# A change to a kernel

A Trainium2 kernel in Tile. Each change is traced through the code before it is run; then its result is given, and at the end why.

## The inputs

From the reference program:

~~~python
kernel_name = 'mk_gps_d1_gnn_r16_cd2c35'
~~~

The reference program's inputs, by name, type and shape:

~~~text
x: float32 [625, 1024]
src: int32 [20000]
dst: int32 [20000]
L0_gnn_W_self0: float32 [1024, 1024]
L0_gnn_W_neigh0: float32 [1024, 1024]
L0_gnn_b0: float32 [1024]
L0_gnn_W_self1: float32 [1024, 1024]
L0_gnn_W_neigh1: float32 [1024, 1024]
L0_gnn_b1: float32 [1024]
L0_mix_Wq: float32 [1024, 1024]
L0_mix_Wk: float32 [1024, 1024]
L0_mix_Wv: float32 [1024, 1024]
L0_mix_Wo: float32 [1024, 1024]
L0_mix_bo: float32 [1024]
L0_ffn_router_w: float32 [1024, 8]
L0_ffn_w1: float32 [8, 1024, 1024]
L0_ffn_w2: float32 [8, 1024, 1024]
L0_ffn_shared_gate_up: float32 [1024, 2048]
L0_ffn_shared_down: float32 [1024, 1024]
L0_ffn_shared_gate_w: float32 [1024, 1]
~~~

## The kernel

This version passes the check below. Parts that the changes do not touch are left out, as marked.

~~~python
from contextlib import ExitStack
import concourse.bass as bass
import concourse.tile as tile
from concourse import mybir
from concourse.bass import ds
from concourse._compat import with_exitstack
from concourse.masks import make_identity
F32 = mybir.dt.float32
F32R = mybir.dt.float32r
F16 = mybir.dt.float16
BF16 = mybir.dt.bfloat16
I32 = mybir.dt.int32
U32 = mybir.dt.uint32
AF = mybir.ActivationFunctionType
ALU = mybir.AluOpType
AX = mybir.AxisListType
N = 625
T = 128
NT = -(-N // T)
NP = N + 1
D = 1024
KT = D // 128
XP = NT * T
E = 20000
NG = 10
ET = 125
CH = E // (ET * NG)
EP = E // (2 * ET)
WIN = 128
SPAN = NP + WIN
BITS = 5
HW = 313
RING = 40
NE = 8
CAPS = (224, 224, 224, 160, 160, 160, 128, 128)
WIDE = 6
REG = sum(CAPS)
OVB = 8
ROWS = REG + OVB * 128
SPARE = NT * T - N
ALL = ROWS + -(-2 * SPARE // 32) * 32
TURNED = [(half, 2 * g + u) for g in range(2) for half in range(2) for u in range(2)]
RANKS = (0, 1, 2, 6, 3, 4, 5, 7)
WARM = 34
MORE = 3
PARTS = ((0, 314), (314, 312))
SPARTS = ((0, 3 * T), (3 * T, NP - 3 * T))
LEAD = 30
EPS = 1e-5
MAGIC = 1.5 * 2.0 ** 23
def rows(t):
    return slice(0, min(T, N - t * T))
def cols(t):
    return slice(t * T, min((t + 1) * T, N))
def pieces(t):
    n = min(T, N - t * T)
    m = n // 16 * 16
    return [(slice(t * T + a, t * T + b), slice(a, b)) for a, b in ((0, m), (m, n)) if b > a]
@with_exitstack
def gps_layer(ctx: ExitStack, tc: tile.TileContext, x, src, dst,
# ... lines 61 to 63 left out
    const = ctx.enter_context(tc.tile_pool(name="const", bufs=1))
    big = ctx.enter_context(tc.tile_pool(name="big", bufs=6))
    wts = ctx.enter_context(tc.tile_pool(name="wts", bufs=3))
    tmp = ctx.enter_context(tc.tile_pool(name="tmp", bufs=5))
    small = ctx.enter_context(tc.tile_pool(name="small", bufs=4))
    psum = ctx.enter_context(tc.tile_pool(name="psum", bufs=8, space=bass.MemoryType.PSUM))
    dram = ctx.enter_context(tc.tile_pool(name="dram", bufs=1, space=bass.MemoryType.DRAM))
    def slot_t(name, dt=F32R):
        t = big.tile([128, KT, XP], dt, name=name, tag="big")
        return t
    def slot_n(name, dt=F32):
        t = big.tile([128, NT, D], dt, name=name, tag="big")
        return t
    def bank(name="ps"):
        return psum.tile([128, 512], F32, name=name, tag="ps")
    def split(srcap, hi, lo, eng=None, order=lambda ins: ins):
        return (order(nc.scalar.copy(hi, srcap)), order((eng or nc.vector).tensor_sub(lo, srcap, hi.bitcast(F32))))
    class Stream:
        def __init__(self, ahead, pair=None):
            self.pair, self.one, self.ready = pair, None, []
            self.todo, self.loaded, self.ahead, self.raw = [], 0, ahead, {}
            self.used = 0
            self.stop, self.more = None, None
        def add(self, ap):
            self.todo.append(ap)
        def load(self, upto):
            while self.loaded < min(upto, len(self.todo), self.stop or upto):
                ap = self.todo[self.loaded]
                if callable(ap):
                    ap = self.todo[self.loaded] = ap()
                if self.one is not None:
                    r = self.one
                elif self.more is not None and self.loaded % 2:
                    r = self.more.tile([128, D], F32, name="wmore", tag="wmore", bufs=MORE)
                else:
                    r = wts.tile([128, D], F32, name="wraw", tag="wraw")
                v = r.rearrange("p (a b) -> p a b", b=ap.shape[2])
                dma = nc.sync.dma_start(v, ap)
                if self.loaded < 3:
                    tc.keep_in_program_order(dma)
                self.raw[self.loaded] = r
                self.loaded += 1
        def next(self, eng=None, into=None, **order):
            if self.ready:
                return self.ready.pop(0)
            i = self.used
            self.used += 1
            self.load(max(i + self.ahead, i + 1))
            ap = self.todo[i]
            r = self.raw.pop(i)
            if into is not None:
                hi, lo = into
            elif self.pair is not None:
                hi, lo = self.pair[:, i % 2, 0, :], self.pair[:, i % 2, 1, :]
            else:
                hi = wts.tile([128, D], F32R, name="whi", tag="whi")
                lo = wts.tile([128, D], F32R, name="wlo", tag="wlo")
            split(r, hi, lo, eng, **order)
            b = ap.shape[2]
            return (hi.rearrange("p (a b) -> p a b", b=b), lo.rearrange("p (a b) -> p a b", b=b))
    st = Stream(3)
    def cols_ap(w, o):
        return w.rearrange("(k p) n -> p k n", p=128)[:, :, o * 128:(o + 1) * 128]
    def rows_ap(w, half, u):
        return w.rearrange("(k p) n -> p k n", p=128)[:, 2 * u:2 * u + 2, half * 512:(half + 1) * 512]
    def row_aps(w):
        return [rows_ap(w, half, u) for half in range(2) for u in range(4)]
    def pair_aps(w):
        v = w.rearrange("(k p) n -> p k n", p=128)
        return [v[:, 4 * g:4 * g + 4, q * 256:(q + 1) * 256] for q in range(4) for g in range(2)]
    def add_ws(w, base=0):
        for o in range(KT):
            st.add(cols_ap(w, base + o))
    def add_ts(w):
        for ap in row_aps(w):
            st.add(ap)
# ... lines 140 to 147 left out
    for o in range(KT):
        st.add(cols_ap(sgu, o))
        st.add(cols_ap(sgu, KT + o))
    def turned_aps(w):
        return [rows_ap(w, half, u) for half, u in TURNED]
    turns, turn_v = None, {}
    def ranked(w, aps, r, i):
        if r not in turn_v:
            turn_v[r] = nc.sync.value_load(turns[0:1, r:r + 1], min_val=0, max_val=NE - 1)
        return aps(w[ds(turn_v[r], 1)].rearrange("e k n -> (e k) n"))[i]
    for r in RANKS:
        for w, aps in ((w1, pair_aps), (w2, row_aps)) if r < WIDE else ((w1, row_aps), (w2, turned_aps)):
            for i in range(8):
                st.add(lambda w=w, aps=aps, r=r, i=i: ranked(w, aps, r, i))
    st.stop = len(st.todo)
    add_ts(sdown)
    def ts_half(xh, xl, accs, first=True, last=True, step=None):
# ... lines 165 to 177 left out
    def ws_tile(xh, xl, accs, parts, last=True, w=None, step=None):
        wh, wl = w or st.next()
        for kt in range(KT):
            for (c0, n), ps in zip(parts, accs):
                c = slice(c0, c0 + n)
                s = last and kt == KT - 1
                nc.tensor.matmul(ps[:, :n], wh[:, kt, :], xh[:, kt, c], start=kt == 0, stop=False)
                nc.tensor.matmul(ps[:, :n], wh[:, kt, :], xl[:, kt, c], start=False, stop=False)
                nc.tensor.matmul(ps[:, :n], wl[:, kt, :], xh[:, kt, c], start=False, stop=s)
            if step:
                step()
    at_ctx = ExitStack()
    atp = at_ctx.enter_context(tc.tile_pool(name="atp", bufs=1))
    edge_ctx = ExitStack()
    edgep = edge_ctx.enter_context(tc.tile_pool(name="edgep", bufs=1))
    warm = const.tile([1, 1], F32, name="warm")
    nc.vector.memset(warm, 1.0)
    nc.scalar.activation(warm, warm, AF.Sqrt)
    epst = const.tile([128, 1], F32, name="epst")
    nc.vector.memset(epst, EPS)
    ident = const.tile([128, 128], F32, name="ident")
    make_identity(nc, ident)
    iota = edgep.tile([128, HW], F16, name="iota")
    nc.gpsimd.iota(iota, pattern=[[1, HW]], base=0, channel_multiplier=0,
                   allow_small_or_imprecise_dtypes=True)
    cold = edgep.tile([128, 512], BF16, name="cold")
# ... lines 204 to 207 left out
    mid = edgep.tile([128, 1], F32, name="mid")
    nc.gpsimd.memset(mid, MAGIC)
    def stats(xt, mv, half=None, order=None):
        st6 = half if half is not None else small.tile([128, 2, 6], F32, name="bnst")
        for h in range(2):
            if half is None:
                order(nc.vector.bn_stats(st6[:mv.shape[0], h, :], xt[:, h * 512:(h + 1) * 512]))
        (order or (lambda ins: ins))(nc.vector.bn_aggr(mv, st6[:mv.shape[0]]))
    def inv_std(var, y, z, a, order=lambda ins: ins):
        order(nc.scalar.activation(y, var, AF.Sqrt, bias=epst[:y.shape[0]]))
        order(nc.vector.tensor_scalar(a, var, EPS, None, op0=ALU.add))
        order(nc.vector.reciprocal(y, y))
        order(nc.vector.tensor_mul(z, y, y))
        order(nc.vector.scalar_tensor_tensor(z, z, -0.5, a, op0=ALU.mult, op1=ALU.mult))
        order(nc.vector.scalar_tensor_tensor(y, z, 1.5, y, op0=ALU.add, op1=ALU.mult))
    def normalise(eng, yt, xt, mean, y, z):
        if eng is nc.vector:
            nc.vector.tensor_scalar(yt, xt, mean, y, op0=ALU.subtract, op1=ALU.mult)
        else:
            nc.vector.scalar_tensor_tensor(z, mean, -1.0, y, op0=ALU.mult, op1=ALU.mult)
            nc.scalar.activation(yt, xt, AF.Identity, bias=z, scale=y)
    def by_k(nat):
        return nat.rearrange("p (c k) -> p k c", k=KT)
    def to_t(nat, t, hi, lo, order=None, both={}):
        for g in range(2):
            ps = bank("pst").rearrange("p (a b) -> p a b", b=128)
            for k in range(4):
                kt = 4 * g + k
                tr = nc.tensor.transpose(ps[:, k, rows(t)], nat[:, kt], ident[rows(t), rows(t)])
                if order:
                    order(tr)
            done = split(ps[:, :, rows(t)], hi[:, 4 * g:4 * g + 4, cols(t)], lo[:, 4 * g:4 * g + 4, cols(t)],
                         **both)
        return done
    def pad(*tiles):
        for t in tiles:
            nc.vector.memset(t[:, :, N:NP].bitcast(F32), 0.0)
    def recip(dsttile, a, scratch):
        nc.vector.reciprocal(dsttile, a)
        nc.vector.scalar_tensor_tensor(scratch, dsttile, -1.0, a, op0=ALU.mult, op1=ALU.mult)
        nc.vector.tensor_scalar(scratch, scratch, 2.0, None, op0=ALU.add)
        nc.vector.tensor_mul(dsttile, dsttile, scratch)
    xnh, xnl = slot_t("xnh"), slot_t("xnl")
    pad(xnh, xnl)
    ei = edgep.tile([EP, 2, 2 * ET], I32, name="ei")
    xts = big.tile([128, NT, D], F32, name="xts", tag="big")
    keep = tc.keep_in_program_order
    def load_x(t):
        for r, p in pieces(t):
            keep(nc.sync.dma_start(xts[p, t, :], x[r, :]))
# ... lines 258 to 264 left out
    lnv = const.tile([128, NT, 2], F32, name="lnv")
    nc.vector.memset(lnv, 1.0)
    lnt = const.tile([128, 3, NT], F32, name="lnt")
    def first_stats(t):
        stats(xts[rows(t), t, :], lnv[rows(t), t, :], order=keep)
    def first_scale(a, b):
        inv_std(lnv[:T, a:b, 1], *(lnt[:T, i, a:b] for i in range(3)), order=keep)
        keep(nc.vector.scalar_tensor_tensor(lnt[:T, 1, a:b], lnv[:T, a:b, 0], -1.0, lnt[:T, 0, a:b],
                                            op0=ALU.mult, op1=ALU.mult))
    def first_norm(t, eng):
        p = rows(t)
        y, z = lnt[p, 0, t:t + 1], lnt[p, 1, t:t + 1]
        if eng is nc.vector:
            keep(nc.vector.tensor_scalar(xts[p, t, :], xts[p, t, :], y, z, op0=ALU.mult, op1=ALU.add))
        else:
            keep(nc.scalar.activation(xts[p, t, :], xts[p, t, :], AF.Identity, bias=z, scale=y))
    def first_turn(t):
        return to_t(xts[rows(t), t, :].rearrange("p (k c) -> p k c", c=128), t, xnh, xnl, keep, dict(order=keep))
    edges = edgep.tile([EP, 2, 2 * ET], F32, name="edges")
    edt = edgep.tile([128, 2, 2, NG, CH // 2], F32, name="edt")
    esrc, edst = edt[:ET, 0], edt[:ET, 1]
    first_dst = edgep.tile([128, NG], F32, name="first_dst")
    first_col = edgep.tile([1, NG], I32, name="first_col")
    def turn_edges():
        pse = bank("psed")[:, :4 * EP].rearrange("p (a b) -> p a b", b=EP)
        for i in range(4):
            nc.tensor.transpose(pse[:ET, i, :], edges[:, i // 2, (i % 2) * ET:(i % 2 + 1) * ET], ident[:EP, :EP])
        keep(nc.scalar.copy(edt[:ET].rearrange("p a h g j -> p (a h) (g j)"), pse[:ET]))
        psf = bank("psf")
        nc.tensor.transpose(psf[:, :EP], edges[:, 1, 0:1].to_broadcast([EP, 128]), ident[:EP, :EP])
        keep(nc.scalar.copy(first_dst, psf[:, :EP].rearrange("p (g j) -> p g j", g=NG)[:, :, 0]))
    kbuf = big.tile([128, 4, NP], F32, name="kbuf", tag="big")
    fourth = big.tile([128, 2, D], F32R, name="fourth", tag="big")
    ksum = const.tile([128, KT], F32, name="ksum")
    krs = const.tile([128, KT], F32, name="krs")
    kscr = const.tile([128, KT], F32, name="kscr")
    def keys_back(o):
        ke = kbuf[:, o % 4, :N]
        for t0, n in ((0, NT - 1), (NT - 1, 1)):
            ps = bank("pskt").rearrange("p (a b) -> p a b", b=128)
            p = rows(t0)
            for t in range(n):
                nc.tensor.transpose(ps[p, t, :], ke[:, cols(t0 + t)], ident)
            nc.scalar.copy(knat[p, t0:t0 + n, o * 128:(o + 1) * 128], ps[p, :n, :])
    def keys_exp(o):
        ke = kbuf[:, o % 4, :N]
        mx = small.tile([128, 2], F32, name="mx")
        nc.vector.reduce_max(mx[:, 0:1], ke, axis=AX.X)
        nc.vector.tensor_scalar(mx[:, 1:2], mx[:, 0:1], -1.0, None, op0=ALU.mult)
        nc.scalar.activation(ke, ke, AF.Exp, bias=mx[:, 1:2], accum_out=ksum[:, o:o + 1])
# ... lines 315 to 327 left out
        c, ps = slice(c0, c0 + n), kps[0]
# ... lines 329 to 340 left out
    def keys_steps(n):
        for _ in range(n):
            k = ks[0]
            ks[0] += 1
            if 10 <= k < 4 * KT + 10 and k % 4 == 2:
                keys_exp((k - 10) // 4)
            if 14 <= k < 4 * KT + 14 and k % 4 == 2:
                keys_back((k - 14) // 4)
            if k < 8 * KT:
                keys_step(k)
    def keys_weights(o):
        wks[o] = st.next(into=(fourth[:, 0, :], fourth[:, 1, :]) if o == 3 else None, order=keep)
# ... lines 353 to 382 left out
    field = edgep.tile([128, 2, NG, CH // 2], F32, name="field")
    srow = edgep.tile([128, 2, NG, CH // 2], F32, name="srow")
    unit = edgep.tile([128, 2, NG, CH // 2], I32, name="unit")
# ... lines 386 to 394 left out
    hot = big.tile([128, RING, 2 * WIN], F16, name="hot", tag="big")
    packed = edgep.tile([128, SPAN], F32, name="packed")
    nc.gpsimd.memset(packed, 0.0)
    def one_hot(h, i, g):
        e = (slice(0, ET), i // 8, g, slice(i % 8, i % 8 + 1))
        nc.vector.tensor_scalar(h[:ET, :WIN], iota[:ET, :WIN], edst[e], None, op0=ALU.is_equal)
        return nc.vector.tensor_scalar(h[:ET, WIN:], iota[:ET, :WIN], srow[e], unit[e].bitcast(F32),
                                       op0=ALU.is_equal, op1=ALU.mult)
    pa, made, counted, hots = [None], [0], [0], []
    def one_hots(n):
        for _ in range(n):
            c = made[0]
            if c < NG * CH:
                made[0] += 1
                hots.append(one_hot(hot[:, c % RING, :], c % CH, c // CH))
    def count_group():
        pa[0] = bank("pa")
        for i in range(CH):
            h = hot[:ET, counted[0] % RING, :]
            counted[0] += 1
            nc.tensor.matmul(pa[0][:, :WIN], h[:, WIN:], h[:, :WIN], start=i == 0, stop=i == CH - 1)
    def place_group():
        g = counted[0] // CH - 1
        with tc.issue_after(hots[-1].ins):
            first_v = nc.vector.value_load(first_col[0:1, g:g + 1], min_val=0, max_val=N - 1)
        to = packed[:T, ds(first_v, WIN)]
        nc.vector.tensor_add(to, to, pa[0][:T, :WIN])
    b0n = const.tile([KT, 128], F32, name="b0n")
    nc.gpsimd.dma_start(b0n, b0.rearrange("(k p) -> k p", p=128))
    b0t = const.tile([128, KT], F32, name="b0t")
# ... lines 425 to 445 left out
    ath = atp.tile([128, NT, XP], F32R, name="ath")
    degs = const.tile([128, 5, NT], F32, name="degs")
    nc.gpsimd.memset(degs, 0.0)
    ones = const.tile([128, 128], F32R, name="ones")
    nc.vector.memset(ones.bitcast(F32), 1.0)
    dinv = const.tile([128, NP], F32, name="dinv")
    def unpack():
        for s in range(NT - 1, 0, -1):
            step = 2.0 ** (BITS * (s - 2))
            part = tmp.tile([128, NP], F32, name="part", tag="tmp")
            nc.scalar.activation(part[:T], packed[:T, :NP], AF.Identity, bias=mid[:T], scale=1.0 / step)
            nc.vector.tensor_scalar(ath[:T, s, :NP], part[:T], MAGIC, None, op0=ALU.subtract)
            nc.vector.scalar_tensor_tensor(packed[:T, :NP], ath[:T, s, :NP].bitcast(F32), -step, packed[:T, :NP],
                                           op0=ALU.mult, op1=ALU.add)
        nc.scalar.activation(ath[:T, 0, :NP], packed[:T, :NP], AF.Identity, scale=2.0 ** (2 * BITS))
        nc.vector.reduce_max(degs[:T, 4, 1:2], ath[:T, NT - 1, :NP].bitcast(F32), axis=AX.X)
    def inverse_degrees():
        nc.vector.tensor_scalar(degs[:T, 1, :], degs[:T, 0, :], 1.0, None, op0=ALU.max)
        recip(degs[:T, 2, :], degs[:T, 1, :], degs[:T, 3, :])
    few = const.tile([1, 4], F32, name="few")
    def degrees():
        for i, (c0, n) in enumerate(PARTS):
            ps = bank("psdg")
            for s in range(NT):
                nc.tensor.matmul(ps[:, :n], ones[rows(s), :], ath[rows(s), s, c0:c0 + n], start=s == 0, stop=s == NT - 1)
            nc.vector.reduce_sum(few[:, i:i + 1], ps[:1, :n], axis=AX.X)
            deg = tmp.tile([128, 2, PARTS[0][1]], F32, name="deg", tag="tmp")
            nc.vector.tensor_scalar(deg[:, 0, :n], ps[:, :n], 1.0, None, op0=ALU.max)
            recip(dinv[:, c0:c0 + n], deg[:, 0, :n], deg[:, 1, :n])
    rare = const.tile([1, 1], I32, name="rare")
    def look():
        ps = bank("psdm")
        for t in range(NT):
            nc.tensor.transpose(ps[rows(t), t:t + 1], dinv[:1, cols(t)], ident[:1, :1])
        for a, b in ((0, NT - 1), (NT - 1, NT)):
            nc.vector.tensor_copy(degs[rows(a), 2, a:b], ps[rows(a), a:b])
        nc.tensor.transpose(ps[:1, 128:128 + T], degs[:T, 4, 1:2], ident[:T, :T])
        nc.vector.reduce_max(few[:, 2:3], ps[:1, 128:128 + T], axis=AX.X)
        nc.vector.tensor_add(few[:, 0:1], few[:, 0:1], few[:, 1:2])
        nc.vector.tensor_scalar(few[:, 0:1], few[:, 0:1], float(E), None, op0=ALU.is_lt)
        nc.vector.scalar_tensor_tensor(rare, few[:, 2:3], 16.0, few[:, 0:1], op0=ALU.is_ge, op1=ALU.add)
    ard = dram.tile([NT * WIN, NP], F32, name="ard")
    atd = dram.tile([N, NP], F32R, name="atd")
    def recount():
        acc = tmp.tile([128, NP], F32, name="acc", tag="tmp")
        sep = tmp.tile([128, 2, HW], F32, name="sep", tag="tmp")
        ct = tmp.tile([128, HW], F32, name="ct", tag="tmp")
# ... lines 493 to 496 left out
        with tc.For_i(0, NT, 1) as r:
            nc.vector.memset(acc, 0.0)
            with tc.For_i(0, NG, 1) as g:
                ps = bank("pa")
                for i in range(CH):
                    h = tmp.tile([128, WIN + HW + 1], F16, name="hrare", tag="tmp")
# ... lines 503 to 513 left out
        for j in range(NT):
            aj = tmp.tile([128, NP], F32, name="aj", tag="tmp")
            nc.gpsimd.dma_start(aj[rows(j)], ard[cols(j), :])
            for s in range(NT):
                ps = bank("psat")
                nc.tensor.transpose(ps[rows(s), rows(j)], aj[rows(j), cols(s)], ident[rows(j), rows(j)])
                al = tmp.tile([128, T], F32R, name="al", tag="tmp")
                split(ps[rows(s), rows(j)], ath[rows(s), s, cols(j)], al[rows(s), rows(j)])
                nc.gpsimd.dma_start(atd[cols(s), cols(j)], al[rows(s), rows(j)])
        for t in range(NT):
            pt = bank("psdt")
            for s in range(NT):
                al = tmp.tile([128, T], F32R, name="al", tag="tmp")
# ... lines 527 to 531 left out
    def low_part(s):
        al = tmp.tile([128, NP], F32R, name="al", tag="tmp")
        nc.gpsimd.dma_start(al[rows(s), :N], atd[cols(s), :N])
        nc.vector.memset(al[rows(s), N:NP].bitcast(F32), 0.0)
        return al
    def inverse(t0, n):
        ps = bank("psd").rearrange("p (a b) -> p a b", b=128)
        for t in range(n):
            p = rows(t0 + t)
            nc.tensor.transpose(ps[:, t, p], degs[p, 2, t0 + t:t0 + t + 1].to_broadcast([p.stop, 128]), ident[p, p])
        c = slice(t0 * T, min((t0 + n) * T, N))
        nc.scalar.copy(dinv[:, c], ps.rearrange("p a b -> p (a b)")[:, :c.stop - c.start])
    xsd = dram.tile([ALL, D], F32, name="xsd")
    ysd = dram.tile([ALL, D], F32, name="ysd")
    zt = const.tile([128, 256], F32, name="zt")
    zrows = [(xsd, r) for r in range(0, ROWS, 256)] + [(ysd, r) for r in range(REG, ROWS, 256)]
    zrows = [(buf, r, min(256, ROWS - r)) for buf, r in zrows]
    def fill():
        for i, (buf, r, n) in enumerate(zrows):
            if i:
                nc.gpsimd.memset(zt, 0.0)
            else:
                nc.gpsimd.tensor_scalar(zt, hself[:, 7, :256], 0.0, 0.0, op0=ALU.max, op1=ALU.min)
            nc.gpsimd.dma_start(buf[r:r + n, :].rearrange("(p a) (c d) -> p (a c) d", p=128, d=256),
                                zt[:, None, :].to_broadcast([128, n // 32, 256]))
        nc.gpsimd.dma_start(ysd[ROWS:, :].rearrange("p (c d) -> p c d", d=256),
                            zt[:ALL - ROWS, None, :].to_broadcast([ALL - ROWS, 4, 256]))
    fill()
    qt = slot_t("qt", F32)
    def queries_back(half, t, q):
        qf, p = q.rearrange("p h d -> p (h d)"), rows(t)
        pt = bank("psqt").rearrange("p (a b) -> p a b", b=128)
        for k in range(4):
            nc.tensor.transpose(pt[:, k, p], qf[p, k * 128:(k + 1) * 128], ident[p, p])
        nc.scalar.copy(qt[:, 4 * half:4 * half + 4, cols(t)], pt[:, :, p])
    def queries(half, accs):
        for t in range(NT):
            p = rows(t)
            ps = accs[t][p, :].rearrange("p (h d) -> p h d", d=64)
            q = tmp.tile([128, 8, 64], F32, name="q", tag="tmp")
            qm = small.tile([128, 3, 8], F32, name="qm")
# ... lines 573 to 580 left out
    accs = [bank("psq") for _ in range(NT)]
    ts_half(xnh, xnl, accs)
    back = iter(list(queries(0, accs)))
    def queries_step(u):
        for a in (next(back, None), next(back, None)):
            if a:
                queries_back(*a)
        if u == 2:
            degrees()
    accs = [bank("psq") for _ in range(NT)]
    ts_half(xnh, xnl, accs, step=queries_step)
    back = iter(list(queries(1, accs)))
    mid_ctx = ExitStack()
    midp = mid_ctx.enter_context(tc.tile_pool(name="midp", bufs=1))
    def values_step(half, u):
        if half == 0:
            for a in (next(back, None), next(back, None)):
                if a:
                    queries_back(*a)
            if u == 3:
                look()
    vnat = None
    for half in range(2):
        accs = [bank("psv") for _ in range(NT)]
        ts_half(xnh, xnl, accs, step=lambda u: values_step(half, u))
# ... lines 606 to 611 left out
    cbd = midp.tile([128, KT, 128], F32, name="cbd")
    nc.gpsimd.memset(cbd, 0.0)
    for o in range(KT):
        ps = bank("psc")
# ... lines 616 to 633 left out
    bsums = big.tile([128, 2, D], F32, name="bsums", tag="big")
# ... lines 635 to 638 left out
    accd = dram.tile([N, D], F32, name="accd")
    for half in range(2):
        hs = slice(half * 512, (half + 1) * 512)
        accs = [bank("pso") for _ in range(NT)]
        ts_half(aoh, aol, accs)
        for t in range(NT):
            xr = tmp.tile([128, 512], F32, name="xr", tag="tmp")
# ... lines 646 to 652 left out
    def neighbours(xh, xl, gh, gl):
        for half in range(2):
            hs = slice(half * 512, (half + 1) * 512)
            accs = [bank("psg") for _ in range(NT)]
            ts_half(xh, xl, accs)
            for t in range(NT):
                split(accs[t][rows(t), :], gh[rows(t), t, hs], gl[rows(t), t, hs])
    g0h, g0l = slot_n("g0h", F32R), slot_n("g0l", F32R)
    neighbours(xnh, xnl, g0h, g0l)
    with tc.If(rare_v > 0, preferred_fallthrough_block=False):
        for s in range(NT):
            al = low_part(s)
            for o in range(KT):
                for c0, n in PARTS:
# ... lines 667 to 670 left out
                    lt = tmp.tile([128, NP], F32, name="lt", tag="tmp")
# ... lines 672 to 675 left out
    def hidden_low(o, hr):
        nc.vector.scalar_tensor_tensor(htl[:, o, :N], hr[:, :N], 0.0, hth[:, o, :N].bitcast(F32),
                                       op0=ALU.max, op1=ALU.subtract)
    hrs = None
    for group in ((0, 1, 2), (3, 4, 5), (6, 7)):
        accs = {o: [bank("psag") for _ in PARTS] for o in group}
        def part(o, s, g, a, start=False, stop=False):
            for (c0, n), ps in zip(PARTS, accs[o]):
                nc.tensor.matmul(ps[:, :n], g[rows(s), s, o * 128:(o + 1) * 128], a[rows(s), s, c0:c0 + n],
                                 start=start, stop=stop)
        for o in group:
            part(o, 0, g0h, ath, start=True)
        for o in group:
# ... lines 689 to 692 left out
            hr = tmp.tile([128, NP], F32, name="hr", tag="tmp")
# ... lines 694 to 705 left out
    for half in range(2):
        hs = slice(half * 512, (half + 1) * 512)
        accs = [bank("psx") for _ in range(NT)]
# ... lines 709 to 725 left out
    xst = const.tile([128, NT, 2, 6], F32, name="xst")
    def turn(tiles):
        for t in tiles:
            to_t(by_k(xfn[rows(t), t, :]), t, xfh, xfl, tc.keep_in_program_order)
    def last_mean(group, before=(), after={}):
        accs = {t: [bank("psm") for _ in range(2)] for t in group}
        def mean(t, s, a, g, start=False, stop=False):
            for h in range(2):
                nc.tensor.matmul(accs[t][h][rows(t), :], a[rows(s), s, cols(t)], g[rows(s), s, h * 512:(h + 1) * 512],
                                 start=start, stop=stop)
        for t in group:
            mean(t, 0, ath, g1h, start=True)
        for t in group:
            mean(t, 0, ath, g1l)
            for s in range(1, NT):
                if (t, s) == (group[0], 2):
                    turn(before)
                mean(t, s, ath, g1h)
                mean(t, s, ath, g1l, stop=s == NT - 1)
            for h in range(2):
                p = rows(t)
                xh = x2[p, t, h * 512:(h + 1) * 512]
                nc.vector.scalar_tensor_tensor(xh, accs[t][h][p, :], degs[p, 2, t:t + 1], xh,
                                               op0=ALU.mult, op1=ALU.add)
                nc.vector.bn_stats(xst[p, t, h, :], xh)
            last_norm(t)
            turn(after.get(t, ()))
    xfh, xfl, xfn = slot_t("xfh"), slot_t("xfl"), slot_n("xfn")
    nc.gpsimd.memset(xfn[96:, NT - 1, :], 0.0)
    pad(xfh, xfl)
    def last_norm(t):
        p = rows(t)
        stats(None, lnv[p, t, :], xst[:, t])
        y, z, a = (lnt[p, i, t:t + 1] for i in range(3))
        inv_std(lnv[p, t, 1:2], y, z, a)
        normalise(nc.scalar if t < NT - 1 else nc.vector, by_k(xfn[p, t, :]),
                  x2[p, t, :].rearrange("p (k c) -> p k c", k=KT), lnv[p, t, 0:1], y, z)
    last_mean((0, 1, 2))
# ... lines 764 to 767 left out
    late = ctx.enter_context(tc.tile_pool(name="late", bufs=1))
    rwf = late.tile([128, KT, 10], F32, name="rwf")
# ... lines 770 to 772 left out
    rwp = late.tile([128, KT, 2, 10], F32R, name="rwp")
    rwz = late.tile([128, KT, 2, 10], F32R, name="rwz")
# ... lines 775 to 777 left out
    lgt = late.tile([20, XP], F32, name="lgt")
    nc.gpsimd.memset(lgt[:, NP:], 0.0)
    def logits():
        for c0, n in PARTS:
            ps = bank("psr")
            c = slice(c0, c0 + n)
            for kt in range(KT):
                nc.tensor.matmul(ps[:20, :n], rwp[:, kt], xfh[:, kt, c], start=kt == 0, stop=False)
                nc.tensor.matmul(ps[:20, :n], rwz[:, kt], xfl[:, kt, c], start=False, stop=kt == KT - 1)
            nc.vector.tensor_copy(lgt[:20, c], ps[:20, :n])
    def shared_mul(o, g, u):
        for i, (c0, n) in enumerate(SPARTS):
            n = min(n, N - c0)
            sx = tmp.tile([128, 3 * T], F32, name="sgt", tag="tmp")
            nc.scalar.activation(sx[:, :n], g[i][:, :n], AF.Silu)
            nc.vector.tensor_mul(sx[:, :n], sx[:, :n], u[i][:, :n])
            done = split(sx[:, :n], sth[:, o, c0:c0 + n], stl[:, o, c0:c0 + n])
        return done[1].ins
    wg, wu = st.next(), st.next()
    ga, up = [bank("psga")], [bank("psup")]
    ws_tile(xfh, xfl, ga, SPARTS[:1], w=wg)
    turn((3,))
    ws_tile(xfh, xfl, up, SPARTS[:1], w=wu)
    to_t(by_k(xfn[rows(4), 4, :]), 4, xfh, xfl)
# ... lines 802 to 808 left out
    it8 = late.tile([128, NE], F32, name="it8")
    nc.gpsimd.iota(it8, pattern=[[1, NE]], base=0, channel_multiplier=0,
                   allow_small_or_imprecise_dtypes=True)
    onesb = late.tile([128, 128], BF16, name="onesb")
    nc.vector.memset(onesb, 1.0)
    before = late.tile([128, 128], BF16, name="before")
    jp = late.tile([128, 128], F32, name="jp")
    nc.gpsimd.iota(jp, pattern=[[1, 128]], base=0, channel_multiplier=-1,
                   allow_small_or_imprecise_dtypes=True)
    nc.vector.tensor_scalar(before, jp, 0.0, None, op0=ALU.is_gt)
    def rt(name, *shape, dt=F32):
        return late.tile([128, *shape], dt, name=name)
    bc = lambda ap, n: ap[:, :, None].to_broadcast([T, NT, n])
    b8 = lambda ap: ap[:, None, :].to_broadcast([T, NT, NE])
    scatters = []
    def after_scatters(dma):
        for name in scatters:
            tc.add_manual_dep(dma.ins, name, mybir.DependencyInfo(
                mybir.DependencyClass.Sync, mybir.DependencyReason.DATA), reason="the rows of every token")
    def expert_load(row, n):
        xb = late.tile([128, 2 * D], F32, name="xb")
        if n == 128:
            after_scatters(nc.gpsimd.dma_start(xb[:, :D], xsd[ds(row, 128), :]))
        else:
            for q in range(4):
                after_scatters(nc.gpsimd.dma_start(
                    xb[q * 32:(q + 1) * 32, :8 * n].rearrange("r (t f) -> r t f", f=256),
                    xsd[ds(row, n), q * 256:(q + 1) * 256].rearrange("(t r) f -> r t f", r=32)))
        return xb
    class Turn:
        def __init__(self, row, n, into=None):
            self.n, self.xb, self.xs, self.left = n, expert_load(row, n), into, None
            self.todo = [(t0, g) for t0 in range(0, n // 32, 4) for g in range(2)]
        def step(self):
            if self.left:
                split(*self.left)
                self.left = None
            if not self.todo:
                return
            n, xb = self.n, self.xb
            if self.xs is None:
                self.xs = big.tile([128, 2, KT, 128] if n == 128 else [128, KT, 2, n], F32R, name="xs", tag="big")
            xs = self.xs
            t0, g = self.todo.pop(0)
            k = slice(4 * g, 4 * g + 4)
            if n == 128:
                ps = bank("psxt").rearrange("p (a b) -> p a b", b=128)
                for i in range(4):
                    nc.tensor.transpose(ps[:, i, :], by_k(xb[:, :D])[:, 4 * g + i], ident)
                self.left = (ps, xs[:, 0, k, :], xs[:, 1, k, :])
            else:
                tb = min(4, n // 32 - t0)
                rows = xb[:, 256 * t0:256 * (t0 + tb)].rearrange("p (t c k) -> p t k c", k=KT, c=32)
                c = slice(32 * t0, 32 * (t0 + tb))
                raw = tmp.tile([128, 4, 32 * tb], F32, name="raw", tag="tmp")
                tc.keep_in_program_order(nc.vector.transpose(
                    raw.rearrange("p k (t r) -> p t k r", r=32), rows[:, :, k]))
                self.left = (raw, xs[:, k, 0, c], xs[:, k, 1, c], nc.gpsimd)
        def all(self):
            while self.todo or self.left:
                self.step()
            return self.xs
    def first(r):
        return sum(CAPS[:r])
    r8 = lambda ap, n=T: ap[:, None, :].to_broadcast([n, NE, NE])
    c8 = lambda ap, n=T: ap[:, :, None].to_broadcast([n, NE, NE])
    turns = rt("turns", NE, dt=I32)
    def scatter(k):
        nc.vector.tensor_add(slot[k], slf[:, k], token[:, 1 + k, :])
        for t in range(NT):
            sc = nc.gpsimd.indirect_dma_start(
                out=xsd[:, :], out_offset=bass.IndirectOffsetOnAxis(ap=slot[k][:, t:t + 1], axis=0),
                in_=xfn[:, t, :], in_offset=None)
            tc.declare_no_dep(sc.ins, group="scatter", reason="every slot is written once")
            tc.add_to_no_dep_group("scatter", sc.ins)
            scatters.append(sc.ins.name)
    for o in range(1, KT):
# ... lines 886 to 914 left out
        if o == 3:
            psn = bank("psn").rearrange("p (t e) -> p t e", e=NE)
            for t in range(NT + 1):
                for s in range(min(t, NT)):
                    nc.tensor.matmul(psn[:, t, :],
                                     onesb[rows(s), :], hot[rows(s), s, :],
                                     start=s == 0, stop=t == NT and s == NT - 1)
                if t < NT:
                    nc.tensor.matmul(psn[:T, t, :], before[rows(t), :T], hot[rows(t), t, :], start=t == 0, stop=True)
# ... lines 924 to 935 left out
            for r in range(1, NE):
                less = CAPS[r - 1] - CAPS[r]
                if less:
                    nc.vector.tensor_scalar(ovt[:T], rank[:T], float(r), 0.0, op0=ALU.subtract, op1=ALU.max)
                    nc.vector.scalar_tensor_tensor(base[:T], ovt[:T], -float(less), base[:T], op0=ALU.mult, op1=ALU.add)
                    nc.vector.tensor_scalar(ovt[:T], rank[:T], float(r), None, op0=ALU.is_ge)
                    nc.vector.scalar_tensor_tensor(cap[:T], ovt[:T], -float(less), cap[:T], op0=ALU.mult, op1=ALU.add)
            nc.vector.tensor_sub(over[:T], cnt, cap[:T])
            nc.vector.tensor_scalar(ovn[:T], over[:T], 0.0, None, op0=ALU.is_gt)
            for m in range(1, 4):
                nc.vector.scalar_tensor_tensor(ovn[:T], over[:T], 128.0 * m, ovn[:T], op0=ALU.is_gt, op1=ALU.add)
            ovb = rt("ovb", NE + 1)
            nc.vector.memset(ovb, 0.0)
            for e in range(NE):
                nc.vector.tensor_add(ovb[:T, e + 1:e + 2], ovb[:T, e:e + 1], ovn[:T, e:e + 1])
            nc.vector.tensor_scalar(ovt[:T], ovb[:T, :NE], 128.0, float(REG), op0=ALU.mult, op1=ALU.add)
            nc.vector.tensor_sub(ovt[:T], ovt[:T], cap[:T])
            nc.vector.tensor_sub(ovt[:T], ovt[:T], base[:T])
# ... lines 954 to 956 left out
            nc.vector.tensor_add(sm[:T], sm[:T], rk[:T, :NT, :])
            nc.vector.tensor_tensor(sm[:T], sm[:T], b8(base[:T]), op=ALU.add)
            slot = [rt(f"slot{k}", NT, dt=I32) for k in range(2)]
            slf, token = rt("slf", 2, NT), rt("token", 3, NT)
            nc.gpsimd.iota(token[:, 0, :], pattern=[[T, NT]], base=0, channel_multiplier=1,
                           allow_small_or_imprecise_dtypes=True)
            for k in range(2):
                nc.gpsimd.tensor_scalar(token[:, 1 + k, :], token[:, 0, :], float(N), None, op0=ALU.is_ge)
                nc.gpsimd.tensor_scalar(slf[:, k], token[:, 0, :], float(ROWS + k * SPARE - N), None, op0=ALU.add)
                nc.gpsimd.tensor_mul(token[:, 1 + k, :], token[:, 1 + k, :], slf[:, k])
            nc.gpsimd.tensor_scalar(token[:, 0, :], token[:, 0, :], float(N), None, op0=ALU.is_lt)
            for k in range(2):
                nc.vector.tensor_mul(sl[:T], sm[:T], oh[k][:T])
                nc.vector.reduce_sum(slf[:T, k], sl[:T], axis=AX.X)
                nc.vector.tensor_mul(slf[:, k], slf[:, k], token[:, 0, :])
            oe, oi = rt("oe", OVB), rt("oi", OVB + 1, dt=I32)
            for j in range(OVB):
                nc.vector.tensor_scalar(ovn[:1], ovb[:1, 1:], float(j), None, op0=ALU.is_le)
                nc.vector.reduce_sum(oe[:1, j:j + 1], ovn[:1], axis=AX.X)
            nc.vector.tensor_scalar(oi[:1, :OVB], oe[:1], float(NE - 1), None, op0=ALU.min)
            nc.vector.tensor_copy(oi[:1, OVB:], ovb[:1, NE:])
            nc.vector.tensor_tensor(above[:1], r8(rank[:1], 1), c8(it8[:1], 1), op=ALU.is_equal)
            nc.vector.tensor_tensor(above[:1], above[:1], r8(it8[:1], 1), op=ALU.mult)
# ... lines 980 to 986 left out
        if o == KT - 1:
            assert len(scatters) == 2 * NT
            turned = {RANKS[0]: Turn(first(RANKS[0]), CAPS[RANKS[0]])}
            turned[RANKS[0]].all()
        done = shared_mul(o, ga, up)
        if o == 4:
            with tc.issue_after(done):
                scatter(1)
    st.more, st.ahead = late, 3 + MORE
    def expert_wide(row, n, xs, early, nxt):
        rest = n - 128
        beside = rest <= 64
        he = big.tile([128, KT, 2 * n], F32R, name="he", tag="big")
        main, more = n + (rest if beside else 0), n + (0 if beside else 128)
        for q in range(KT // 2):
            ps = [bank("pse") for _ in range(2)]
            for g in range(2):
                wh, wl = st.next()
                if early and q:
                    early.step()
                for a in range(2):
                    for k in range(4):
                        kt = 4 * g + k
                        c = slice(a * 128, (a + 1) * 128)
                        def low():
                            nc.tensor.matmul(ps[a][:, :n], wl[:, k, c], xs[:, kt, 0, :], start=False, stop=False)
                        if kt == KT - 1:
                            low()
                        nc.tensor.matmul(ps[a][:, :2 * n], wh[:, k, c], xs[:, kt], start=kt == 0, stop=kt == KT - 1)
                        if kt < KT - 1:
                            low()
            s = tmp.tile([128, 2, n], F32, name="set", tag="tmp")
            for a in range(2):
                nc.scalar.copy(s[:, a, :], ps[a][:, n:2 * n])
                nc.vector.tensor_add(s[:, a, :], ps[a][:, :n], s[:, a, :])
            nc.scalar.activation(s, s, AF.Silu)
            h2 = he[:, 2 * q:2 * q + 2]
            if beside:
                nc.scalar.copy(h2[:, :, :n], s)
                for a0, b0, m in ((0, main, 128), (128, more, rest)):
                    nc.vector.tensor_sub(h2[:, :, b0:b0 + m], s[:, :, a0:a0 + m], h2[:, :, a0:a0 + m].bitcast(F32))
            else:
                split(s, h2[:, :, :n], h2[:, :, n:])
        for half in range(2):
            accs = [bank("psy") for _ in range(2)]
            for u in range(4):
                if half or u > 1:
                    nxt().step()
                wh, wl = st.next()
                rows_product(accs[0], lambda kt, p: he[:, kt, p * main:p * main + 128], u, wh, wl)
                if beside:
                    for k in range(2):
                        kt = 2 * u + k
                        f, e = kt == 0, kt == KT - 1
                        both = (accs[1][:2 * rest], he[:, kt, 128:128 + 2 * rest], wh[:, k, :])
                        low = (accs[1][:rest], he[:, kt, 128:n], wl[:, k, :])
                        for m in (low, both) if e else (both, low):
                            nc.tensor.matmul(*m, start=f and m is both, stop=e and m is both)
                else:
                    rows_product(accs[1][:rest], lambda kt, p: he[:, kt, 128 + p * n:n + p * n], u, wh, wl)
            expert_out(row, accs[:1], half, nc.vector.tensor_copy)
            y = tmp.tile([128, 512], F32, name="y", tag="tmp")
            if beside:
                nc.scalar.copy(y[:rest], accs[1][rest:2 * rest])
                nc.vector.tensor_add(y[:rest], accs[1][:rest], y[:rest])
            else:
                nc.vector.tensor_copy(y[:rest], accs[1][:rest])
            nc.gpsimd.dma_start(ysd[ds(row + 128, rest), half * 512:(half + 1) * 512], y[:rest])
    def expert_out(row, accs, half, copy):
        for b, acc in enumerate(accs):
            y = tmp.tile([128, 512], F32, name="y", tag="tmp")
            copy(y, acc)
            nc.gpsimd.dma_start(ysd[ds(row + b * 128, 128), half * 512:(half + 1) * 512], y)
    def rows_product(acc, h, u, wh, wl):
        for k in range(2):
            kt = 2 * u + k
            nc.tensor.matmul(acc, h(kt, 0), wh[:, k, :], start=kt == 0, stop=False)
            nc.tensor.matmul(acc, h(kt, 0), wl[:, k, :], start=False, stop=False)
            nc.tensor.matmul(acc, h(kt, 1), wh[:, k, :], start=False, stop=kt == KT - 1)
    def expert_narrow(row, xs, nxt):
        he = big.tile([128, 2, KT, 128], F32R, name="he", tag="big")
        s = [None, None]
        def turn(g):
            ps = bank("psht").rearrange("p (a b) -> p a b", b=128)
            for k in range(4):
                nc.tensor.transpose(ps[:, k, :], s[g][:, k * 128:(k + 1) * 128], ident)
            split(ps, he[:, 0, 4 * g:4 * g + 4, :], he[:, 1, 4 * g:4 * g + 4, :])
        for half in range(2):
            acc = bank("pse")
            for u in range(4):
                wh, wl = nxt()
                rows_product(acc, lambda kt, p: xs[:, p, kt], u, wh, wl)
                if half and u == 0:
                    turn(0)
            s[half] = tmp.tile([128, 512], F32, name="set", tag="tmp")
            nc.scalar.activation(s[half], acc, AF.Silu)
        accs = [bank("psy") for _ in range(2)]
        for i, (half, u) in enumerate(TURNED):
            wh, wl = nxt()
            rows_product(accs[half], lambda kt, p: he[:, p, kt], u, wh, wl)
            if i == 0:
                turn(1)
        for half in range(2):
            expert_out(row, accs[half:half + 1], half, nc.scalar.copy)
    def turn_of(i):
        r = RANKS[i]
        if r not in turned:
            turned[r] = Turn(first(r), CAPS[r])
        return turned[r]
    for i, r in enumerate(RANKS):
        xs = turned[r].xs
        if r >= WIDE:
            expert_narrow(first(r), xs, st.next)
            continue
        two = i + 2 < NE and RANKS[i + 1] >= WIDE
        turn_of(i + 1)
        expert_wide(first(r), CAPS[r], xs, turned[RANKS[i + 1]] if two else None,
                    lambda: turn_of(i + 2 if two else i + 1))
    st.stop = None
    st.load(st.used + st.ahead)
    st.ready = [st.next(), st.next()]
    n_over = nc.values_load(oi[0:1, OVB:OVB + 1], min_val=0, max_val=OVB)
    with tc.If(n_over > 0, preferred_fallthrough_block=False):
        with tc.For_i(0, n_over, 1) as j:
            ej = nc.values_load(oi[0:1, ds(j, 1)], min_val=0, max_val=NE - 1)
            row = REG + j * 128
            ovw = big.tile([128, 2, 2, D], F32R, name="ovw", tag="big")
            ov = Stream(1, pair=ovw)
            for w, aps in ((w1, row_aps), (w2, turned_aps)):
                for a in aps(w[ds(ej, 1)].rearrange("e k n -> (e k) n")):
                    ov.add(a)
            turn = Turn(row, 128)
            ov.one = turn.xb[:, D:]
            expert_narrow(row, turn.all(), ov.next)
    ys = [slot_n(f"ys{k}") for k in range(2)]
    for t in range(NT):
        for k in range(2):
            nc.gpsimd.indirect_dma_start(
                out=ys[k][:, t, :], out_offset=None, in_=ysd[:, :],
                in_offset=bass.IndirectOffsetOnAxis(ap=slot[k][:, t:t + 1], axis=0))
    for half in range(2):
        hs = slice(half * 512, (half + 1) * 512)
        accs = [bank("psz") for _ in range(NT)]
        ts_half(sth, stl, accs)
        for t in range(NT):
            r = rows(t)
            o = x2[r, t, hs]
            for k in range(2):
                nc.vector.scalar_tensor_tensor(o, ys[k][r, t, hs], top[r, t, k:k + 1], o, op0=ALU.mult, op1=ALU.add)
            nc.vector.scalar_tensor_tensor(o, accs[t][r, :], sg[r, t:t + 1], o, op0=ALU.mult, op1=ALU.add)
            for r, p in pieces(t):
                nc.sync.dma_start(out[r, hs], x2[p, t, hs])
_INS = ['x', 'src', 'dst', 'L0_gnn_W_self0', 'L0_gnn_W_neigh0', 'L0_gnn_b0', 'L0_gnn_W_self1',
# ... lines 1140 to 1142 left out
_OUTS = [((N, D), 'float32')]
def kernel(**inputs):
    import numpy as _np
    import concourse.bacc as _bacc
    import concourse.tile as _tile
    from concourse import mybir as _mybir
    from concourse.bass_utils import run_bass_kernel_spmd as _run
    nc = _bacc.Bacc("TRN2", target_bir_lowering=False, num_devices=1)
    arrays, args = {}, []
    for name in _INS:
        a = _np.ascontiguousarray(inputs[name])
        arrays[f"in_{name}_dram"] = a
        args.append(nc.dram_tensor(f"in_{name}_dram", a.shape, _mybir.dt.from_np(a.dtype), kind="ExternalInput").ap())
    for i, (shape, dtype) in enumerate(_OUTS):
        dt = _mybir.dt.from_np(_np.dtype(dtype))
        args.append(nc.dram_tensor(f"out_{i}_dram", shape, dt, kind="ExternalOutput").ap())
    with _tile.TileContext(nc) as tc:
        gps_layer(tc, *args)
    r = _run(nc, [arrays], core_ids=[0])
    got = tuple(r.results[0][f"out_{i}_dram"] for i in range(len(_OUTS)))
    return got[0]
~~~

## The check

Each version is built for the chip and then run in the instruction-level simulator with its race detector on. The run must end, and the outputs must be finite and agree with the reference within bounds. A version can fail by a data race, a semaphore race, a deadlock, NaN or inf, wrong values, a read of memory that it has not written, or a refusal by the build. The simulator fills memory that was never written with NaN and refuses most reads of bytes that still belong to an earlier tile. Tile gives a tile its slot at its first write; tiles of one tag take their slots in the order in which the code first writes them, while other ready work may be reordered; a deadlock over slots is found when the kernel is built.

## Change 1, to the kernel above

~~~diff
--- before.py
+++ after.py
@@ -836,7 +836,8 @@
                     xsd[ds(row, n), q * 256:(q + 1) * 256].rearrange("(t r) f -> r t f", r=32)))
         return xb
     class Turn:
-        def __init__(self, row, n, into=None):
+        def __init__(self, row, n, into=None, bank=bank):
+            self.bank = bank
             self.n, self.xb, self.xs, self.left = n, expert_load(row, n), into, None
             self.todo = [(t0, g) for t0 in range(0, n // 32, 4) for g in range(2)]
         def step(self):
@@ -852,7 +853,7 @@
             t0, g = self.todo.pop(0)
             k = slice(4 * g, 4 * g + 4)
             if n == 128:
-                ps = bank("psxt").rearrange("p (a b) -> p a b", b=128)
+                ps = self.bank("psxt").rearrange("p (a b) -> p a b", b=128)
                 for i in range(4):
                     nc.tensor.transpose(ps[:, i, :], by_k(xb[:, :D])[:, 4 * g + i], ident)
                 self.left = (ps, xs[:, 0, k, :], xs[:, 1, k, :])
@@ -993,7 +994,7 @@
             with tc.issue_after(done):
                 scatter(1)
     st.more, st.ahead = late, 3 + MORE
-    def expert_wide(row, n, xs, early, nxt):
+    def expert_wide(row, n, xs, early, nxt, aside=None):
         rest = n - 128
         beside = rest <= 64
         he = big.tile([128, KT, 2 * n], F32R, name="he", tag="big")
@@ -1044,6 +1045,8 @@
                             nc.tensor.matmul(*m, start=f and m is both, stop=e and m is both)
                 else:
                     rows_product(accs[1][:rest], lambda kt, p: he[:, kt, 128 + p * n:n + p * n], u, wh, wl)
+                if aside and (half, u) == (0, 0):
+                    aside(accs)
             expert_out(row, accs[:1], half, nc.vector.tensor_copy)
             y = tmp.tile([128, 512], F32, name="y", tag="tmp")
             if beside:
@@ -1063,8 +1066,9 @@
             nc.tensor.matmul(acc, h(kt, 0), wh[:, k, :], start=kt == 0, stop=False)
             nc.tensor.matmul(acc, h(kt, 0), wl[:, k, :], start=False, stop=False)
             nc.tensor.matmul(acc, h(kt, 1), wh[:, k, :], start=False, stop=kt == KT - 1)
-    def expert_narrow(row, xs, nxt):
-        he = big.tile([128, 2, KT, 128], F32R, name="he", tag="big")
+    def expert_narrow(row, xs, nxt, he=None, bank=bank):
+        if he is None:
+            he = big.tile([128, 2, KT, 128], F32R, name="he", tag="big")
         s = [None, None]
         def turn(g):
             ps = bank("psht").rearrange("p (a b) -> p a b", b=128)
@@ -1093,31 +1097,39 @@
         if r not in turned:
             turned[r] = Turn(first(r), CAPS[r])
         return turned[r]
+    def overflow(accs):
+        n_over = nc.values_load(oi[0:1, OVB:OVB + 1], min_val=0, max_val=OVB)
+        with tc.If(n_over > 0, preferred_fallthrough_block=False):
+            with tc.For_i(0, n_over, 1) as j:
+                ej = nc.values_load(oi[0:1, ds(j, 1)], min_val=0, max_val=NE - 1)
+                row = REG + j * 128
+                ovw = big.tile([128, 2, 2, D], F32R, name="ovw", tag="big")
+                ov = Stream(1, pair=ovw)
+                for w, aps in ((w1, row_aps), (w2, turned_aps)):
+                    for a in aps(w[ds(ej, 1)].rearrange("e k n -> (e k) n")):
+                        ov.add(a)
+                both = big.tile([128, 2, 2, KT, 128], F32R, name="both", tag="big")
+                banks = [bank(f"psov{i}") for i in range(4)]
+                count = {"psxt": 0, "psht": 0, "pse": 2, "psy": 2}
+                def own(name):
+                    count[name] += 1
+                    return banks[count[name] - 1]
+                turn = Turn(row, 128, both[:, 0], own)
+                ov.one = turn.xb[:, D:]
+                expert_narrow(row, turn.all(), ov.next, both[:, 1], own)
+            for acc in accs:
+                nc.tensor.matmul(acc[:64, :128], zt[:, :64], zt[:, :128], start=False, stop=False)
     for i, r in enumerate(RANKS):
         xs = turned[r].xs
         if r >= WIDE:
             expert_narrow(first(r), xs, st.next)
             continue
         two = i + 2 < NE and RANKS[i + 1] >= WIDE
-        turn_of(i + 1)
+        if i:
+            turn_of(i + 1)
         expert_wide(first(r), CAPS[r], xs, turned[RANKS[i + 1]] if two else None,
-                    lambda: turn_of(i + 2 if two else i + 1))
+                    lambda: turn_of(i + 2 if two else i + 1), None if i else overflow)
     st.stop = None
-    st.load(st.used + st.ahead)
-    st.ready = [st.next(), st.next()]
-    n_over = nc.values_load(oi[0:1, OVB:OVB + 1], min_val=0, max_val=OVB)
-    with tc.If(n_over > 0, preferred_fallthrough_block=False):
-        with tc.For_i(0, n_over, 1) as j:
-            ej = nc.values_load(oi[0:1, ds(j, 1)], min_val=0, max_val=NE - 1)
-            row = REG + j * 128
-            ovw = big.tile([128, 2, 2, D], F32R, name="ovw", tag="big")
-            ov = Stream(1, pair=ovw)
-            for w, aps in ((w1, row_aps), (w2, turned_aps)):
-                for a in aps(w[ds(ej, 1)].rearrange("e k n -> (e k) n")):
-                    ov.add(a)
-            turn = Turn(row, 128)
-            ov.one = turn.xb[:, D:]
-            expert_narrow(row, turn.all(), ov.next)
     ys = [slot_n(f"ys{k}") for k in range(2)]
     for t in range(NT):
         for k in range(2):
~~~

### Trace

1. The diff, hunk by hunk.
- `Turn.__init__` takes a `bank` argument and keeps it as `self.bank`.
- `Turn.step` draws "psxt" from `self.bank` (PSUM tag "ps", 8 slots).
- `expert_wide` takes `aside` and calls `aside(accs)` after `(half, u) == (0, 0)` of the second product, with both "psy" accumulation groups open.
- `expert_narrow` takes `he` and `bank` from the caller.
- New `overflow(accs)`: the `tc.If` and `For_i` move here, with "big" tiles `ovw` and `both`, four banks `psov0..3` handed out by `own`, and a closing matmul of `zt` with `zt` into `acc[:64, :128]`.
- Rank loop: `turn_of(1)` is skipped for i = 0; `overflow` is passed only for i = 0.
- Removed: `st.load(...)`, `st.ready = [...]` and the old `If` after the loop.

2. The skipped `turn_of(1)`. For i = 0, r = 0 and `RANKS[1] = 1 < WIDE`, so `two` is false and `early` is None. `nxt()` is first called at half 0, u = 2 and builds `turned[1]` there. It is called at u = 2, 3 and then u = 0..3 of half 1: six steps. With n = 224, `range(0, 7, 4)` gives t0 = 0, 4, so four todo items; step 5 does the last `split`. `turned[1].xs` is complete before i = 1 reads it. The lambda reads `i` and `two` during the same trip, so they hold the right values.

3. PSUM slots at the `If`. n = 224, rest = 96, `beside` is false. The eight "pse" banks of the first product are read out before it ends. `accs[0]` and `accs[1]` are live, and the body adds four: 6 of 8.

4. The mapping in `own`. "psxt" gives banks 0, 1; "pse" starts at 2 and gives banks 2, 3; "psht" gives 0, 1; "psy" gives 2, 3. The highest index is 3. The python dict is run once at trace time, so every trip uses the same mapping.
- Order of `Turn(row, 128).all()`: step 1 transposes into bank 0; step 2 splits bank 0 and fills bank 1; step 3 splits bank 1.
- `turn(0)` rewrites bank 0 at half 1, u = 0, after that split. `turn(1)` rewrites bank 1 later still.
- `nc.scalar.activation(s[half], acc, AF.Silu)` reads banks 2 and 3 before `accs = [bank("psy") ...]` restarts them with `start=kt == 0`.
- TURNED is (0,0), (0,1), (1,0), (1,1), (0,2), (0,3), (1,2), (1,3); each half begins at u = 0, kt = 0, in its own bank. `turn(1)` comes after i = 0, and `he[:, p, 4:]` is first read at u = 2.
All reuse is on one tile object, so Tile orders each rewrite behind the earlier readers.

5. "big" slots at the `If`, 6 in all. Live outside: `sth`, `stl` (read by the last `ts_half`), `xs` of rank 0 (last read in the first product, so releasable), `he` of rank 0 (read again at u = 1..3), and `x2` if it is a "big" tile; its allocation is left out. `xfn` ends with the scatters, `xfh`/`xfl` with the shared products. That is sth, stl, he, x2 = 4, plus `ovw` and `both` = 6. `both` is 2·2·8·128·4 = 16384 bytes, under the 20480 of `slot_t` (8·640·4). `ovw` is 2·2·1024·4 = 16384. The count fits exactly once `xs` is released, and its readers all precede the block.

6. The tile `xb`, pool `late`, one slot. Rank 0's `xb` is fully read by `turned[RANKS[0]].all()` before the loop. Because `turn_of(1)` is deferred, no other `xb` holds the slot when the body writes its own; rank 1's load comes at u = 2, after the block. `after_scatters` still orders the body's load behind the ten scatter DMAs, and `xsd` rows from REG = 1408 on were zeroed by `fill()` (ROWS = 1408 + 1024 = 2432). `oi` is written in the shared loop, earlier.

7. "tmp" and stream tiles. The body uses "set" twice and "y" twice from 5 slots; the outer `s` tiles are consumed. `ov` takes raw data from `turn.xb[:, D:]` and splits into `ovw`, touching neither "wraw", "whi", "wlo" nor "wmore". The prefetched `st` tiles simply stay live across the block.

8. The removed `st.load` and `st.ready`. `st.stop = None` stays. The next `st.next()` in `ts_half(sth, stl, accs)` finds `ready` empty and runs `self.load(max(i + self.ahead, i + 1))`, which loads the `sdown` pieces itself. Only prefetch is lost. `ts_half` is left out. The `ys` gathers read `ysd`, a DRAM tile whose overflow rows are now written earlier; Tile orders the gather behind those writes.

9. The new matmul, accumulation side. `start=False, stop=False` into `acc[:64, :128]`. At u = 0, `rows_product` wrote `accs[0]` on 128 partitions and `accs[1][:96]`, 512 columns, the first with `start=True`. The Trainium skill, "PSUM — Partial Sum Buffer", states that a matmul without the first flag adds where the written-bit is set, and that a first flag clears only the bank of its own output. The body's starts hit banks `psov0..3`, other live tiles. Partitions 0..63, columns 0..127 have their bits set, so the product is added. `zt` is 128 × 256 and last written by `nc.gpsimd.memset(zt, 0.0)`, so the addend is 0.

10. The new matmul, operand side. Is `zt` a legal operand as written? It is declared `zt = const.tile([128, 256], F32, name="zt")`, so both operands are plain F32, one dtype, in SBUF, K = 128, M = 64, N = 128, output fp32 in PSUM. The printed accumulating neighbours use F32R pairs (`he`, `wh`, `wl`) or 16-bit pairs. F32 matmul operands are named as a case in the Trainium skill, "TensorE: Matmul & The Clock Gate": fast weight load is off for FP32 input, and a matmul of that dtype otherwise runs. No transposing mode is involved. The neighbours on TensorE are the last "psy" matmul of the body and, after the block, u = 1 of `rows_product`; all start at partition 0, so no two row tiles share a bank. On an F32 matmul joining a group opened in F32R, the Trainium skill does not say; the accumulation itself is fp32 either way.

11. Both paths of the `If`. With n_over = 0 the block is skipped and the group continues at u = 1 with the bits from u = 0 intact. With n_over = 1..8, j runs to 7 and row = 1408 + 896 = 2304, last row 2431, inside ROWS. The closing matmuls sit inside the `If` but after the loop, writing tiles whose slots were given outside, at u = 0.

12. Weighing. Slot counts close at 6 of 8 PSUM banks and 6 of 6 "big" slots, the latter resting on `x2` being one tile and on the release of rank 0's `xs`; a shortfall would show as a deadlock at build. The `xb` slot is freed by `if i: turn_of(i + 1)`. The riskiest new access is the `zt` matmul into the open "psy" groups; `start=kt == 0` in `rows_product` at u = 0 sets the bits it adds onto, and `nc.gpsimd.memset(zt, 0.0)` makes the addend zero. No fault follows from the printed lines, so the forecast is a pass, with a slot deadlock or a refusal around the open group as the remaining risks.

Verdict before the run: it passes the check (chance of passing: 62 in 100).

### Result

The version passed the check. It also gave the right result on a Trainium2 chip.

## Why change 1 passed

A near version deadlocked:

~~~text
DeadlockException: Deadlock detected!
Tile psxt_7275 (needed by I-7245, BassTileLoopBlock from kernel.py::1102) is waiting for a slot of tag 'ps' of pool 'psum' (bufs=8); only 2 of that tag's slots are held (by psy_7210, psy_7211), but this control-flow block can't start until as many are free as its body uses.
If the tiles on a line above must be live at the same time, raise bufs= for their tag or give some of them another tag.
  line 1165, in kernel: with _tile.TileContext(nc) as tc:
~~~

From that version to this one:

~~~diff
--- before.py
+++ after.py
@@ -837,5 +837,6 @@
         return xb
     class Turn:
-        def __init__(self, row, n, into=None):
+        def __init__(self, row, n, into=None, bank=bank):
+            self.bank = bank
             self.n, self.xb, self.xs, self.left = n, expert_load(row, n), into, None
             self.todo = [(t0, g) for t0 in range(0, n // 32, 4) for g in range(2)]
@@ -853,5 +854,5 @@
             k = slice(4 * g, 4 * g + 4)
             if n == 128:
-                ps = bank("psxt").rearrange("p (a b) -> p a b", b=128)
+                ps = self.bank("psxt").rearrange("p (a b) -> p a b", b=128)
                 for i in range(4):
                     nc.tensor.transpose(ps[:, i, :], by_k(xb[:, :D])[:, 4 * g + i], ident)
@@ -1066,5 +1067,5 @@
             nc.tensor.matmul(acc, h(kt, 0), wl[:, k, :], start=False, stop=False)
             nc.tensor.matmul(acc, h(kt, 1), wh[:, k, :], start=False, stop=kt == KT - 1)
-    def expert_narrow(row, xs, nxt, he=None):
+    def expert_narrow(row, xs, nxt, he=None, bank=bank):
         if he is None:
             he = big.tile([128, 2, KT, 128], F32R, name="he", tag="big")
@@ -1109,7 +1110,12 @@
                         ov.add(a)
                 both = big.tile([128, 2, 2, KT, 128], F32R, name="both", tag="big")
-                turn = Turn(row, 128, both[:, 0])
+                banks = [bank(f"psov{i}") for i in range(4)]
+                count = {"psxt": 0, "psht": 0, "pse": 2, "psy": 2}
+                def own(name):
+                    count[name] += 1
+                    return banks[count[name] - 1]
+                turn = Turn(row, 128, both[:, 0], own)
                 ov.one = turn.xb[:, D:]
-                expert_narrow(row, turn.all(), ov.next, both[:, 1])
+                expert_narrow(row, turn.all(), ov.next, both[:, 1], own)
             for acc in accs:
                 nc.tensor.matmul(acc[:64, :128], zt[:, :64], zt[:, :128], start=False, stop=False)
~~~

The place where the near version failed is tag "ps" (8 slots), because the overflow loop now runs while the two "psy" banks of rank 0 are held open. The rule comes from the message: a control-flow block "can't start until as many are free as its body uses".

In the near version the body called `bank` itself: "psxt" twice in `Turn.step` (n = 128, two todo items), then "pse", "psht" and "psy" twice each in `expert_narrow`, 8 tiles. With `psy_7210` and `psy_7211` held, 6 were free, and those two are released only after u = 1..3, which follow the block. So `psxt_7275` waited for ever; the build gave no program.

`banks = [bank(f"psov{i}") for i in range(4)]` cuts the body to 4 tiles, 2 + 4 = 6 of 8, and `own` hands banks 0, 1 to "psxt" and "psht", banks 2, 3 to "pse" and "psy". Each rewrite is on the same tile, so Tile orders it behind the earlier `split` or Silu.

The kernel before the change had the same eight `bank` calls in its loop, but the block stood after the rank loop, where no printed line holds a "ps" tile. The chip run gave the right result; whether these inputs make `n_over` positive is not shown.

The trace in hindsight. Step 3 decided it: two live "psy" banks plus four in the body, 6 of 8, with step 4 checking the reuse in `own`. It counted without stating the block rule of the message, which for four `psov` tiles gives the same total. Step 5 rested on the left-out allocation of `x2`, step 8 on the left-out `ts_half`, step 10 on silence about F32 joining an F32R group. The pass settles that the "big" slots suffice and that the build accepts the `zt` matmul into the open group. Whether that matmul and the loop body executed depends on `n_over`, which no message shows.

To carry over. When a `tc.If` or `For_i` block is moved to a point where tiles of a tag that its body does not use are held across it, count the tiles of that tag that the body allocates, add those held outside, and compare the sum with `bufs`.
